# A change to a kernel

A Trainium2 kernel in raw Bass. Each change is traced through the code before it is run; then its result is given, and at the end why.

## The inputs

The reference program's inputs, by name, type and shape:

~~~text
L0_attn_x: float32 [8, 1024, 128]
L0_attn_W_in: float32 [512, 128]
L0_attn_conv_w: float32 [256, 4]
L0_attn_conv_b: float32 [256]
L0_attn_W_x: float32 [96, 256]
L0_attn_W_dt: float32 [256, 64]
L0_attn_b_dt: float32 [256]
L0_attn_A_log: float32 [256, 16]
L0_attn_Dp: float32 [256]
L0_attn_W_out: float32 [128, 256]
L0_ffn_Wqkv: float32 [384, 128]
L0_ffn_bqkv: float32 [384]
L0_ffn_Wo: float32 [128, 128]
L0_ffn_bo: float32 [128]
L0_ffn_g1: float32 [128]
L0_ffn_be1: float32 [128]
L0_ffn_g2: float32 [128]
L0_ffn_be2: float32 [128]
L0_ffn_Wg: float32 [8, 128]
L0_ffn_W1: float32 [8, 128, 512]
L0_ffn_b1: float32 [8, 512]
L0_ffn_W2: float32 [8, 512, 128]
L0_ffn_b2: float32 [8, 128]
~~~

## The kernel

This version passes the check below. Parts that the changes do not touch are left out, as marked.

~~~python
from contextlib import ExitStack
import concourse.bass as bass
from concourse import mybir
ALU = mybir.AluOpType
ACT = mybir.ActivationFunctionType
AX = mybir.AxisListType
F32 = mybir.dt.float32
BF16 = mybir.dt.bfloat16
I32 = mybir.dt.int32
P = 128
SEQS, LENGTH, D = 8, 1024, 128
DI, NST, RANK, TAPS = 256, 16, 64, 4
HEADS, HD, EXPERTS, DF = 4, 32, 8, 512
EPS = 1e-5
HALF = 512
# ... lines 16 to 22 left out
def mamba(nc, sem, carrier, banks, sel, ident, half_neg, x, w_in_t, per_channel, w_x_t, w_dt_t, w_out_t, x1, late_loads, s_late):
    ctx = ExitStack()
    def sb(name, shape, dt=F32):
        return ctx.enter_context(nc.sbuf_tensor(name, shape, dt))
    with ctx:
# ... lines 28 to 71 left out
        on = sb("on", [P, TT, D])
# ... lines 73 to 137 left out
        def _(sp):
            for dst, src in ((w_in[:, :], w_in_t),
# ... lines 140 to 144 left out
                sp.dma_start(dst, src).then_inc(s_w, 16)
            def load_x(f):
                sp.dma_start(xin[:, :, :], x_t[bass.ds(f, 1)].rearrange("o p t d -> (o p) t d")).then_inc(s_xin, 16)
            def store_x1(t):
                for j in range(TT):
                    sp.dma_start(x1_t[bass.ds(t, 1), j].rearrange("o a l d -> (o a) l d"),
                                 x1t[:, j, :]).then_inc(s_x1st, 16)
            def step(g):
                if not isinstance(g, int) or g + 2 < STEPS:
                    sp.wait_ge(s_xn, g + 2)
                    load_x(g + 2)
                if isinstance(g, int) and g == 0:
                    for dst, src in late_loads:
                        sp.dma_start(dst, src).then_inc(s_late, 16)
                else:
                    sp.wait_ge(s_x1, g)
                    store_x1(g - 1)
                sp.dma_start(xres[:, :, :], x_t[bass.ds(g, 1)].rearrange("o p t d -> (o p) t d")).then_inc(s_xres, 16)
            load_x(0)
            sp.wait_ge(s_xn, 1)
            load_x(1)
            step(0)
            with sp.Fori(1, STEPS - 2) as g:
                step(g)
            step(STEPS - 2)
            step(STEPS - 1)
            sp.wait_ge(s_x1, STEPS)
            store_x1(STEPS - 1)
            sp.wait_ge(s_x1st, 16 * TT * STEPS)
        @block.tensor
        def _(pe):
            def f_transpose(f):
                pe.wait_ge(s_xn, f + 1)
                if not isinstance(f, int) or f >= 1:
                    pe.wait_ge(s_sp, 2 * f)
                for t in range(TT):
                    mm = pe.transpose(m1[:, t * P:(t + 1) * P], xn[:, t, :], ident[:, :])
# ... lines 182 to 209 left out
            def spread(g, n):
# ... lines 211 to 217 left out
                pe.matmul(ps_b[n % 2][:, :], sel[:, n, :], rhs, start=True, stop=True).then_inc(s_brep, 1)
                if not early:
                    pe.wait_ge(s_cs, k - 1)
                pe.matmul(ps_c[n % 2][:, :], sel[:, NST + n, :], rhs, start=True, stop=True).then_inc(s_crep, 1)
# ... lines 222 to 271 left out
        def _(act):
            def f_xnT(f):
# ... lines 274 to 276 left out
                act.activation(xnT[:, :], m1[:, :], ACT.Copy).then_inc(s_xnT, 1)
            def f_xcp(f, c):
# ... lines 279 to 282 left out
                act.activation(xcp[:, c, TAPS - 1:], m1[:, :], ACT.Copy).then_inc(s_xcp, 1)
# ... lines 284 to 301 left out
            def f_split(f):
# ... lines 303 to 306 left out
                act.activation(bcf[0:32, :], m1[0:32, :], ACT.Copy).then_inc(s_hi, 1)
                if not isinstance(f, int) or f >= 1:
                    act.wait_ge(s_dt, 2 * f)
                act.activation(dlow[64:128, :], m1[64:128, :], ACT.Copy).then_inc(s_dlow, 1)
            def f_mid(f):
# ... lines 312 to 315 left out
                act.activation(mid0[:, :], res1[:, :], ACT.Copy).then_inc(s_mid, 1)
                act.activation(bcf[32:64, :], res1[:, :], ACT.Copy).then_inc(s_mid, 1)
# ... lines 318 to 338 left out
            def c_copy(g, n):
# ... lines 340 to 343 left out
                act.activation(crep[:, n % RING, :], ps_c[n % 2][:, :], ACT.Copy).then_inc(s_cs, 1)
# ... lines 345 to 366 left out
            act.activation(aneg[:, :, :], aneg[:, :, :], ACT.Copy, scale=-1.0).then_inc(s_aneg, 1)
# ... lines 368 to 374 left out
        def _(dve):
            def norm_stats(src, st, mean_var, s_bn, s_var, var_eps, count):
# ... lines 377 to 380 left out
                dve.sem_inc(carrier, 1)
# ... lines 382 to 386 left out
                dve.tensor_scalar(var_eps[:, :], mean_var[:, :, 1], EPS, None, ALU.add).then_inc(s_var, 1)
# ... lines 388 to 409 left out
            def f_tap(f, k):
                for c in range(CH):
# ... lines 412 to 415 left out
                    dve.scalar_tensor_tensor(out=cacc[:, c, :], in0=xcp[:, c, k:k + HALF], scalar=cw[:, c, k:k + 1],
                                             in1=cacc[:, c, :], op0=ALU.mult, op1=ALU.add).then_inc(s_tap, 1)
            def f_res(f):
# ... lines 419 to 423 left out
                dve.tensor_tensor(res1[:, :], m1[0:32, :], bcf[0:32, :], ALU.subtract).then_inc(s_res, 1)
            def f_lo(f):
                bcf = bcs[:, parity(f), :]
                dve.wait_ge(s_mid, 2 * f + 2)
                dve.tensor_tensor(bcf[64:96, :], res1[:, :], mid0[:, :], ALU.subtract).then_inc(s_bcs, 1)
            def f_delta(f):
# ... lines 430 to 433 left out
                dve.tensor_tensor(delta[:, parity(f), :, :], sp_abs[:, :, :], sp_relu[:, :, :], ALU.add).then_inc(s_delta, 1)
            def make_bx(g, n):
# ... lines 436 to 442 left out
                dve.tensor_tensor(bx[:, n % 2, :, :], u[:, parity(g), :, :], b, ALU.mult).then_inc(s_bx, 1)
            def scan(g, n):
# ... lines 445 to 450 left out
                for c in range(CH):
                    dve.tensor_tensor_scan(hbuf[:, n % RING, c, :], abuf[:, n % RING, c, :], bx[:, n % 2, c, :],
                                           hstate[:, bass.ds(g * (NST * CH) + n * CH + c, 1)],
                                           ALU.mult, ALU.add).then_inc(s_scan, 1)
# ... lines 455 to 459 left out
            def t_skip(t):
# ... lines 461 to 463 left out
                for c in range(CH):
                    dve.scalar_tensor_tensor(out=yd[:, c, :], in0=xc[:, parity(t), c, :], scalar=dpw[:, c:c + 1],
                                             in1=ps_y[c][:, :], op0=ALU.mult, op1=ALU.add).then_inc(s_yd, 1)
            def t_gate(t):
# ... lines 468 to 470 left out
                dve.tensor_tensor(yg[:, :, :], yd[:, :, :], zs[:, parity(t), :, :], ALU.mult).then_inc(s_yg, 1)
# ... lines 472 to 513 left out
            dve.memset(ccarry[:, 0:SEQS, :, :], 0.0).then_inc(s_consts, 1)
# ... lines 515 to 527 left out
        def _(pool):
            pool.memset(sel[:, :, :], 0.0).then_inc(s_sel0, 1)
            pool.memset(ident[:, :], 0.0).then_inc(s_sel0, 1)
# ... lines 531 to 533 left out
            for part in range(3):
# ... lines 535 to 537 left out
                pool.wait_ge(s_sel0, 3 + part)
            pool.sem_inc(s_sel, 1)
            def f_rstd(f):
                pool.wait_ge(s_fvar, f + 1)
                pool.tensor_tensor(rstd[:, :], vare[:, :], half_neg[:, :], ALU.pow).then_inc(s_frstd, 1)
            def f_u(f):
# ... lines 544 to 546 left out
                pool.tensor_tensor(u[:, parity(f), :, :], delta[:, parity(f), :, :], xc[:, parity(f), :, :], ALU.mult).then_inc(s_u, 1)
            def product(g, n):
# ... lines 549 to 554 left out
                pool.tensor_tensor(cm[:, n % RING, :, :], hbuf[:, n % RING, :, :], c, ALU.mult).then_inc(s_cm, 1)
            def t_rstd(t):
                pool.wait_ge(s_tvar, t + 1)
                pool.tensor_tensor(trstd[:, :], tvare[:, :], half_neg[:, :], ALU.pow).then_inc(s_trstd, 1)
            def t_add(t):
# ... lines 560 to 563 left out
                pool.tensor_tensor(x1t[:, :, :], on[:, :, :], xres[:, :, :], ALU.add).then_inc(s_x1, 1)
# ... lines 565 to 586 left out
POS = 16
CAP = SEQS * LENGTH + P
ROW = 2 * D + 1
QUADS = 18
TILES = 4 * QUADS
SCALE = HD ** -0.5
MASKED = -1e30
def attention(nc, sem, carrier, banks, ident, half_neg, w, shared, x1, routed):
    ctx = ExitStack()
    def sb(name, shape, dt=F32):
        return ctx.enter_context(nc.sbuf_tensor(name, shape, dt))
    with ctx:
        ps_s, ps_t, ps_o, ps_ot = banks[0:2], banks[2], banks[3], banks[4]
# ... lines 600 to 602 left out
        before = sb("before", [P, P], BF16)
# ... lines 604 to 626 left out
        rstd1 = sb("b_rstd1", [P, GT])
# ... lines 628 to 643 left out
        more = sb("more", [P, EXPERTS, SEQS * LENGTH // P])
        tiles = sb("tiles", [P, EXPERTS])
        tend = sb("tend", [P, EXPERTS])
        onesr = sb("onesr", [P, EXPERTS])
        full = sb("full", [P, TILES, EXPERTS])
        part = sb("part", [P, TILES, EXPERTS])
        te = sb("te", [P, TILES])
# ... lines 651 to 656 stand in the diff
        names = """masks_cleared masks_made kz_cleared xg_loaded0 xg_loaded1 b_stats b_variance b_rstd b_normed b_transposed
            xT_copied q_projected k_projected q_copied k_copied v_projected v_copied xb_ready scores max_found max_subtracted
# ... lines 659 to 665 stand in the diff
            return (j if isinstance(j, int) else j.guaranteed_mod_val) % 2
        def loads(j):
            return 8 * (j - parity(j)) + 16
        def past(j, n):
            if isinstance(j, int):
                return j >= n
            assert j.min_val >= n, "peel more groups"
            return True
# ... lines 674 to 683 left out
        def has(j):
            return not isinstance(j, int) or 0 <= j < GROUPS
        def lagged(part, j, i, lag):
            j, i = (j, i - lag) if i >= lag else (j - 1, i - lag + GT)
            if has(j):
                part(j, i)
        block = ctx.enter_context(nc.Block())
        @block.sync
        def _(sp):
            def load_x(j):
                if past(j, 2):
                    sp.wait_ge(S["b_normed"], j - 1)
                    sp.sem_inc(carrier, 1)
                    sp.wait_ge(S["b_stats"], 2 * (j - 1))
                    sp.sem_inc(carrier, 1)
                sp.dma_start(xg[:, parity(j), :, :], x1_g[bass.ds(j, 1)].rearrange("o p w d -> (o p) w d"))\
                  .then_inc(S[f"xg_loaded{parity(j)}"], 16)
            def load_pk(j):
                if past(j, 2):
                    sp.wait_ge(S[f"rows_scattered{parity(j)}"], 8 * GT * (j - parity(j)))
                    sp.sem_inc(carrier, 1)
# ... lines 705 to 713 left out
        def _(pe):
            def b_transpose(j):
# ... lines 716 to 718 left out
                if past(j, 4):
                    pe.wait_ge(S["yT_copied"], j - 3)
# ... lines 721 to 723 left out
            def project_q(j):
                pe.wait_ge(S["xT_copied"], j + 1)
                pe.matmul(ps_a[:, :], w["wqk"][:, 0:D], xT[:, :], start=True, stop=True).then_inc(S["q_projected"], 1)
            def project_k(j):
                pe.wait_ge(S["q_copied"], j + 1)
                pe.matmul(ps_a[:, :], w["wqk"][:, D:2 * D], xT[:, :], start=True, stop=True)\
                  .then_inc(S["k_projected"], 1)
# ... lines 731 to 765 left out
            def turn_o(j, i):
# ... lines 767 to 772 left out
            def project_o(j, i):
                pe.wait_ge(S["oT_copied"], j * GT + i + 1)
                if i == 0 and past(j, 1):
# ... lines 776 to 778 left out
            def turn_y(j):
                pe.wait_ge(S["y_ready"], j + 1)
                pe.wait_ge(S["v_copied"], at_most(j + 4, GROUPS))
                for w_ in range(GT):
                    mm = pe.transpose(ps_a[:, w_ * P:(w_ + 1) * P], pk[:, parity(j), w_, 0:D], ident[:, :])
                mm.then_inc(S["y_transposed"], 1)
            def logits(j):
                pe.wait_ge(S["yT_copied"], j + 1)
                if past(j, 1):
# ... lines 788 to 792 left out
            def ranks(j):
                pe.wait_ge(S["cum_ready"], j + 1)
                pe.matmul(ps_l[:, 64:64 + GT * EXPERTS], before[:, :], hot_h[:, :, :], start=True, stop=False)
                pe.matmul(ps_l[:, 64:64 + GT * EXPERTS], ones[:, :], cum_h[:, :, :], start=False, stop=True)\
# ... lines 797 to 804 stand in the diff
                        turn_y(j - 3)
                    if s == 1 and has(j - 3):
# ... lines 807 to 822 stand in the diff
            pe.wait_ge(S["dest_ready"], GROUPS)
            pe.matmul(ps_l[:, 0:EXPERTS], ones[:, :], cum_h[:, 0, :], start=True, stop=True)\
              .then_inc(S["counts_ready"], 1)
        @block.scalar
        def _(act):
            def copy_xT(j):
                act.wait_ge(S["b_transposed"], j + 1)
                if past(j, 1):
                    act.wait_ge(S["v_projected"], j)
                act.activation(xT[:, :], ps_a[:, :], ACT.Copy).then_inc(S["xT_copied"], 1)
            def copy_q(j):
                act.wait_ge(S["q_projected"], j + 1)
                if past(j, 2):
                    act.wait_ge(S["scores"], GT * (j - 1))
                act.activation(qT[:, parity(j), :], ps_a[:, :], ACT.Identity, bias=w["bqk"][:, 0:1])\
                   .then_inc(S["q_copied"], 1)
# ... lines 839 to 851 left out
            def copy_pT(j, i):
# ... lines 853 to 856 left out
                act.activation(pT[:, i % 2, :, :], ps_t[:, :].rearrange("p (h q) -> p h q", h=HEADS), ACT.Copy)\
                   .then_inc(S["pT_copied"], 1)
            def copy_oT(j, i):
# ... lines 860 to 863 left out
                act.activation(oT[:, i % 2, :], ps_ot[:, 0:P], ACT.Copy).then_inc(S["oT_copied"], 1)
            def copy_yT(j):
                act.wait_ge(S["y_transposed"], j + 1)
                if past(j, 1):
                    act.wait_ge(S["logits_ready"], j)
# ... lines 869 to 884 stand in the diff
            run_slots(slot, act)
        @block.vector
        def _(dve):
            def stats(src, st, mean_var, s_bn, s_var, var_eps, j):
# ... lines 889 to 892 left out
                dve.sem_inc(carrier, 1)
# ... lines 894 to 897 left out
                dve.tensor_scalar(var_eps[:, :], mean_var[:, :, 1], EPS, None, ALU.add).then_inc(s_var, 1)
# ... lines 899 to 901 left out
            def b_norm(j):
                dve.wait_ge(S["b_rstd"], j + 1)
                if past(j, 2):
                    dve.wait_ge(S["b_transposed"], j - 1)
                    dve.wait_ge(S["xb_ready"], j - 1)
                for t in range(GT):
                    i = dve.tensor_scalar(xn[:, parity(j), t, :], xg[:, parity(j), t, :], mv[:, t, 0:1],
                                          rstd[:, t:t + 1], ALU.subtract, ALU.mult)
                i.then_inc(S["b_normed"], 1)
            def copy_v(j):
# ... lines 912 to 915 left out
                dve.tensor_tensor(va[:, parity(j), :, :, 0:HD],
                                  ps_a[:, :].rearrange("p (w h e) -> p w h e", w=GT, h=HEADS),
                                  bias.broadcast_to([P, GT, HEADS, HD]), ALU.add).then_inc(S["v_copied"], 1)
            def less_max(j, i):
# ... lines 920 to 926 left out
                dve.tensor_tensor(sub[:, i % 2, :, :], sc, mx[:, i % 2, :].unsqueeze(2).broadcast_to([P, HEADS, P]),
                                  ALU.subtract).then_inc(S["max_subtracted"], 1)
# ... lines 929 to 939 left out
            def residual(j):
# ... lines 941 to 944 left out
                dve.tensor_tensor(r1[:, :, :], ps_p[:, :].rearrange("p (w d) -> p w d", w=GT), xb[:, parity(j), :, :],
                                  ALU.add).then_inc(S["r1_ready"], 1)
# ... lines 947 to 956 left out
            def choose(j):
                lg = ps_l[:, 0:GT * EXPERTS].rearrange("p (w e) -> p w e", w=GT)
                chain, c = S["route_chain"], 5
# ... lines 960 to 962 left out
                dve.tensor_reduce(lmax[:, :], lg, AX.X, ALU.max).then_inc(chain, 1)
                dve.wait_ge(chain, c * j + 1)
                dve.tensor_tensor(eq[:, :, :], lg, lmax[:, :].unsqueeze(2).broadcast_to([P, GT, EXPERTS]), ALU.is_equal)\
                   .then_inc(chain, 1)
                dve.wait_ge(chain, c * j + 2)
                order = shared["order"][:, :].unsqueeze(1).broadcast_to([P, GT, EXPERTS])
                dve.tensor_tensor(eqr[:, :, :], eq[:, :, :], order, ALU.mult).then_inc(chain, 1)
                dve.wait_ge(chain, c * j + 3)
                dve.tensor_reduce(rmax[:, :], eqr[:, :, :], AX.X, ALU.max).then_inc(chain, 1)
                dve.wait_ge(chain, c * j + 4)
                dve.tensor_tensor(hot[:, :, :], eqr[:, :, :], rmax[:, :].unsqueeze(2).broadcast_to([P, GT, EXPERTS]),
                                  ALU.is_equal).then_inc(chain, 1)
                dve.wait_ge(chain, c * j + 5)
# ... lines 976 to 987 left out
            def place(j):
# ... lines 989 to 995 left out
                dve.tensor_tensor(pose[:, :, :], pose[:, :, :], hot[:, :, :], ALU.mult).then_inc(S["row_ids"], 1)
                dve.wait_ge(S["row_ids"], 5 * j + 2)
                dve.tensor_reduce(dest[:, :], pose[:, :, :], AX.X, ALU.add).then_inc(S["row_ids"], 1)
                dve.wait_ge(S["row_ids"], 5 * j + 3)
                if past(j, 2):
                    dve.wait_ge(S[f"rows_scattered{parity(j)}"], 8 * GT * (j - parity(j)))
                dve.tensor_copy(desti[:, parity(j), :], dest[:, :]).then_inc(S["row_ids"], 1)
                dve.tensor_copy(pk[:, parity(j), :, 2 * D].bitcast(I32), shared["ids"][:, bass.ds(j * GT, GT)])\
# ... lines 1004 to 1006 left out
            def slot(j):
                for s in range(GT):
                    if has(j):
                        less_max(j, s)
                    if s == 0 and has(j + 1):
                        b_stats(j + 1)
                    if s == 0 and has(j - 2):
                        residual(j - 2)
                    if s == 1 and has(j + 1):
                        b_norm(j + 1)
                    if s == 1 and has(j - 3):
                        choose(j - 3)
                    if s == 2 and has(j - 2):
                        norm1(j - 2)
                    if s == 3 and has(j - 3):
                        place(j - 3)
# ... lines 1023 to 1028 stand in the diff
            dve.memset(kz[:, 1, :, :, :], 0.0).then_inc(S["kz_cleared"], 1)
            dve.wait_ge(S["kz_cleared"], 1)
            run_slots(slot, dve)
            chain = S["table_chain"]
            steps = [0]
            def link(i):
                steps[0] += 1
                i.then_inc(chain, 1)
                dve.wait_ge(chain, steps[0])
# ... lines 1038 to 1041 left out
            dve.wait_ge(S["counts_ready"], 1)
            link(dve.tensor_copy(cnt[:, :], ps_l[:, 0:EXPERTS]))
            link(dve.tensor_tensor(padf[:, 0:EXPERTS], cnt[:, :], shared["pad"][:, 0:EXPERTS], ALU.add))
            link(dve.tensor_copy(padf[:, EXPERTS:], shared["pad"][:, EXPERTS:EXPERTS + 1]))
            dve.tensor_copy(padi[:, :], padf[:, :]).then_inc(S["pad_indices"], 1)
            n128 = SEQS * LENGTH // P
            link(dve.tensor_tensor(more[:, :, :], cnt[:, :].unsqueeze(2).broadcast_to([P, EXPERTS, n128]),
                                   shared["multiples"][:, :].unsqueeze(1).broadcast_to([P, EXPERTS, n128]), ALU.is_gt))
            link(dve.tensor_reduce(tiles[:, :], more[:, :, :], AX.X, ALU.add))
            link(dve.tensor_tensor_scan(tend[:, :], onesr[:, :], tiles[:, :], 0.0, ALU.mult, ALU.add))
            index = shared["index"][:, :].unsqueeze(2).broadcast_to([P, TILES, EXPERTS])
            link(dve.tensor_tensor(full[:, :, :], tend[:, :].unsqueeze(1).broadcast_to([P, TILES, EXPERTS]), index,
                                   ALU.is_le))
            link(dve.tensor_reduce(te[:, :], full[:, :, :], AX.X, ALU.add))
            link(dve.tensor_tensor(part[:, :, :], full[:, :, :],
                                   tiles[:, :].unsqueeze(1).broadcast_to([P, TILES, EXPERTS]), ALU.mult))
            link(dve.tensor_reduce(tfirst[:, :], part[:, :, :], AX.X, ALU.add))
            link(dve.tensor_tensor(trow[:, :], shared["index"][:, :], tfirst[:, :], ALU.subtract))
            link(dve.tensor_scalar(live[:, :], te[:, :], float(EXPERTS), float(P), ALU.is_lt, ALU.mult))
            link(dve.tensor_tensor(trow[:, :], trow[:, :], live[:, :], ALU.mult))
            link(dve.scalar_tensor_tensor(out=trow[:, :], in0=te[:, :], scalar=float(CAP), in1=trow[:, :],
                                          op0=ALU.mult, op1=ALU.add))
# ... lines 1064 to 1069 stand in the diff
            pool.memset(mask_r[:, :, :], MASKED).then_inc(S["masks_cleared"], 1)
            pool.memset(before[:, :], 1.0).then_inc(S["masks_cleared"], 1)
            pool.memset(ones[:, :], 1.0).then_inc(S["masks_made"], 1)
            pool.wait_ge(S["masks_cleared"], 3)
            v = mask_l[:, :].rearrange("p (a l) -> p a l", l=POS)
# ... lines 1075 to 1082 left out
            pool.memset(padrow[:, 0:2 * D], 0.0).then_inc(S["pad_row"], 1)
            pool.tensor_copy(padrow[:, 2 * D:].bitcast(I32), shared["ids"][:, GT * GROUPS:]).then_inc(S["pad_row"], 1)
            def root(out, var_eps, s_var, s_out, j):
                pool.wait_ge(s_var, j + 1)
                pool.tensor_tensor(out[:, :], var_eps[:, :], half_neg[:, :], ALU.pow).then_inc(s_out, 1)
            def row(i):
                return w["rows"][:, i, :].unsqueeze(1).broadcast_to([P, GT, D])
            def with_bias(j):
                pool.wait_ge(S["b_normed"], j + 1)
                if past(j, 2):
                    pool.wait_ge(S["r1_ready"], j - 1)
                pool.tensor_tensor(xb[:, parity(j), :, :], xn[:, parity(j), :, :], row(1), ALU.add)\
                    .then_inc(S["xb_ready"], 1)
            def scale_y(j):
# ... lines 1097 to 1099 left out
                pool.tensor_tensor(yg[:, :, :], yn[:, :, :], row(2), ALU.mult).then_inc(S["y_scaled"], 1)
# ... lines 1101 to 1103 left out
                pool.tensor_tensor(pk[:, parity(j), :, 0:D], yg[:, :, :], row(3), ALU.add).then_inc(S["y_ready"], 1)
            def scatter(j):
                pool.wait_ge(S["dest_ready"], j + 1)
                pool.wait_ge(S[f"pk_x1_loaded{parity(j)}"], loads(j))
                pool.wait_ge(S["y_ready"], j + 1)
                pool.sem_inc(carrier, 1)
                for t in range(GT):
                    pool.indirect_dma_start(
                        out=routed[:, :], out_offset=bass.IndirectOffsetOnAxis(ap=desti[:, parity(j), t:t + 1], axis=0),
                        in_=pk[:, parity(j), t, :], in_offset=None).then_inc(S[f"rows_scattered{parity(j)}"], 16)
            def slot(j):
                if has(j + 1):
                    root(rstd, vare, S["b_variance"], S["b_rstd"], j + 1)
                if has(j - 2):
                    root(rstd1, vare1, S["r1_variance"], S["r1_rstd"], j - 2)
                if has(j):
                    with_bias(j)
                if has(j - 2):
                    scale_y(j - 2)
                if has(j - 3):
                    scatter(j - 3)
            run_slots(slot, pool)
            pool.wait_ge(S["pad_indices"], 1)
            pool.wait_ge(S["pad_row"], 2)
            for e in range(EXPERTS + 1):
                pool.indirect_dma_start(
                    out=routed[:, :], out_offset=bass.IndirectOffsetOnAxis(ap=padi[:, e:e + 1], axis=0),
                    in_=padrow[:, :], in_offset=None).then_inc(S["pad_scattered"], 16)
# ... lines 1132 to 1138 stand in the diff
        return ctx.enter_context(nc.sbuf_tensor(name, shape, dt))
    with ctx:
        ps_yt, ps_h, ps_t, ps_f = banks[0:2], banks[2:4], banks[4:6], banks[6:8]
        rows = sb("rows", [P, SLOTS, 4, ROW])
# ... lines 1143 to 1152 stand in the diff
        z3 = sb("z3", [P, 4, D])
        z4 = sb("z4", [P, 4, D])
        res = sb("res", [P, 2, 4, D])
        stat = [sb(f"d_stat{i}", [P, 4, 6]) for i in range(2)]
# ... lines 1157 to 1165 stand in the diff
                return q % n
            assert q.out_of_modulus % n == 0
            return q.guaranteed_mod_val % n
        def past(q, n):
            if isinstance(q, int):
                return q >= n
            assert q.min_val >= n, "peel more quads"
            return True
        def run_slots(slot, engine):
            for q in range(SLOTS):
                slot(q)
# ... lines 1177 to 1183 stand in the diff
            if isinstance(q, int) and not 0 <= q < QUADS:
                return None
            return q, i
        block = ctx.enter_context(nc.Block())
        @block.sync
# ... lines 1189 to 1195 stand in the diff
                                          max_val=EXPERTS * CAP)
                    sp.dma_start(rows[:, fixed(q, SLOTS), i, :], routed[bass.ds(first, P), :])\
                      .then_inc(S[f"rows_loaded{fixed(q, SLOTS)}"], 16)
# ... lines 1199 to 1208 stand in the diff
                tile = q * 4 + i
                if i == 0:
                    s = fixed(q, SLOTS)
                    pe.wait_ge(S[f"rows_loaded{s}"], (q - s) // SLOTS * 64 + 64)
                if not isinstance(q, int) or tile >= 2:
                    pe.wait_ge(S["yT_copied"], tile - 1)
                pe.transpose(ps_yt[i % 2][:, 0:P], rows[:, fixed(q, SLOTS), i, 0:D], ident[:, :])\
                  .then_inc(S["y_transposed"], 1)
            def expert_of(tile):
                return pe.value_load(shared["tile_expert"][0:1, bass.ds(tile, 1)], min_val=0, max_val=EXPERTS - 1)
            def hidden(q, i):
# ... lines 1220 to 1223 left out
                pe.matmul(ps_h[i % 2][:, :], sel[:, bass.ds(e, 1), :].rearrange("p o m -> p (o m)"), bparts[:, 0:DF],
                          start=True, stop=False)
                pe.wait_ge(S["yT_copied"], tile + 1)
                pe.matmul(ps_h[i % 2][:, :], yT[:, i % 2, :], w["w1"][:, bass.ds(e, 1), :].rearrange("p o f -> p (o f)"),
                          start=False, stop=True).then_inc(S["hidden_summed"], 1)
            def turn_h(q, i):
                tile = q * 4 + i
                pe.wait_ge(S["hidden_ready"], tile + 1)
                if not isinstance(q, int) or tile >= 2:
                    pe.wait_ge(S["hT_copied"], tile - 1)
                for k in range(DF // P):
                    mm = pe.transpose(ps_t[i % 2][:, k * P:(k + 1) * P], hid[:, i % 2, k * P:(k + 1) * P], ident[:, :])
                mm.then_inc(S["hidden_transposed"], 1)
            def outward(q, i):
                tile = q * 4 + i
                e = expert_of(tile)
                if i == 0 and past(q, 2):
                    pe.wait_ge(S["z0_ready"], q - 1)
                dst = ps_f[fixed(q, 2)][:, i * D:(i + 1) * D]
                pe.matmul(dst, sel[:, bass.ds(e, 1), :].rearrange("p o m -> p (o m)"), bparts[:, DF:], start=True,
                          stop=False)
                pe.wait_ge(S["hT_copied"], tile + 1)
                for k in range(DF // P):
                    mm = pe.matmul(dst, hT[:, i % 2, k, :],
                                   w["w2"][:, bass.ds(e, 1), k, :].rearrange("p o d -> p (o d)"),
                                   start=False, stop=k == DF // P - 1)
                mm.then_inc(S["expert_summed"], 1)
            def slot(q):
                for i in range(4):
                    for lag, part in enumerate((turn_y, hidden, turn_h, outward)):
# ... lines 1254 to 1261 stand in the diff
            def copy_yT(q, i):
                tile = q * 4 + i
                act.wait_ge(S["y_transposed"], tile + 1)
                if not isinstance(q, int) or tile >= 2:
                    act.wait_ge(S["hidden_summed"], tile - 1)
                act.activation(yT[:, i % 2, :], ps_yt[i % 2][:, 0:P], ACT.Copy).then_inc(S["yT_copied"], 1)
            def relu(q, i):
                tile = q * 4 + i
                act.wait_ge(S["hidden_summed"], tile + 1)
# ... lines 1271 to 1306 stand in the diff
                    i = dve.bn_stats(stat[n][:, t, :], src[:, t, :])
                i.then_inc(s_bn, 1)
                dve.wait_ge(s_bn, 2 * q + 1)
                dve.sem_inc(carrier, 1)
                for t in range(4):
# ... lines 1312 to 1314 left out
                dve.tensor_scalar(vare[n][:, :], mv[n][:, :, 1], EPS, None, ALU.add).then_inc(S[f"variance{n}"], 1)
            def norm(dst, src, n, q, done):
                dve.wait_ge(S[f"rstd{n}"], q + 1)
                for t in range(4):
                    i = dve.tensor_scalar(dst[:, t, :], src[:, t, :], mv[n][:, t, 0:1], rstd[n][:, t:t + 1],
                                          ALU.subtract, ALU.mult)
                i.then_inc(S[done], 1)
            def add_y(q):
                dve.wait_ge(S["expert_summed"], 4 * (q + 1))
                if past(q, 1):
                    dve.wait_ge(S["z1_ready"], q)
                dve.tensor_tensor(z0[:, :, :], ps_f[fixed(q, 2)][:, :].rearrange("p (t d) -> p t d", t=4),
                                  rows[:, fixed(q, SLOTS), :, 0:D], ALU.add).then_inc(S["z0_ready"], 1)
                dve.wait_ge(S["z0_ready"], q + 1)
                stats(z0, 0, q)
            def norm2(q):
# ... lines 1331 to 1336 stand in the diff
            def norm3(q):
                if past(q, 1):
                    dve.wait_ge(S["res_ready"], q)
                norm(z4, z3, 1, q, "z4_ready")
            def quad(q):
# ... lines 1342 to 1398 stand in the diff
def build(nc, x, w_in_t, per_channel, w_x_t, w_dt_t, w_out_t, wqkv_t, bqk, wo_t, wg_t, rows, biases, w1, w2,
          consts, ids, out):
    x1 = nc.dram_tensor("x1_rows", [SEQS * LENGTH, D], F32, kind="Internal").ap()
    routed = nc.dram_tensor("routed", [EXPERTS * CAP + P, ROW], F32, kind="Internal").ap()
    with ExitStack() as ctx:
        def sb(name, shape, dt=F32):
            return ctx.enter_context(nc.sbuf_tensor(name, shape, dt))
        def sem(name):
            return ctx.enter_context(nc.semaphore(name))
        banks = [ctx.enter_context(nc.psum_tensor(f"bank{i}", [P, 512], F32)) for i in range(8)]
        sel = sb("sel", [96, 2 * NST, P], BF16)
        ident = sb("ident", [P, P])
# ... lines 1411 to 1417 stand in the diff
                         "tile_expert": sb("tile_expert", [1, TILES], I32)}
        for name, n in TABLE:
            shared[name] = table[:, at:at + n]
# ... lines 1421 to 1434 stand in the diff
    import numpy as np
    import concourse.bacc as bacc
    from concourse.bass_utils import run_bass_kernel_spmd
    a = {k: np.asarray(v) for k, v in inputs.items()}
# ... lines 1439 to 1443 left out
    cols = {"order": np.tile(EXPERTS - np.arange(EXPERTS), (P, 1)),
            "region": np.tile(CAP * np.arange(EXPERTS), (P, 1)),
            "pad": p[:, None] + CAP * np.arange(EXPERTS + 1)[None, :],
            "multiples": np.tile(P * np.arange(SEQS * LENGTH // P), (P, 1)),
            "index": np.tile(np.arange(TILES), (P, 1))}
    consts = np.concatenate([cols[name] for name, _ in TABLE], 1).astype(np.float32)
    tile, half = np.divmod(np.arange(GROUPS * GT), 2)
    ids = (p[:, None] // POS) * LENGTH + p[:, None] % POS + half[None, :] * HALF + tile[None, :] * POS
    ids = np.concatenate([ids, np.full((P, 1), 1 << 20)], 1).astype(np.int32)
    arrays = {
        "x": a["L0_attn_x"].reshape(SEQS, 2, HALF, D).transpose(1, 0, 2, 3).reshape(-1, D),
# ... lines 1455 to 1477 left out
~~~

## The check

Each version is built for the chip and then run in the instruction-level simulator with its race detector on. The run must end, and the outputs must be finite and agree with the reference within bounds. A version can fail by a data race, a semaphore race, a deadlock, NaN or inf, wrong values, a read of memory that it has not written, or a refusal by the build. The simulator fills memory that was never written with NaN and refuses most reads of bytes that still belong to an earlier tile.

## Change 1, to the kernel above

~~~diff
--- before.py
+++ after.py
@@ -651,6 +651,8 @@
         tfirst = sb("tfirst", [P, TILES])
         trow = sb("trow", [P, TILES])
         live = sb("live", [P, TILES])
+        bres = sb("bias_residual", [EXPERTS, DF + D])
+        bmid = sb("bias_mid", [EXPERTS, DF + D], BF16)
         padrow = sb("padrow", [P, ROW])
         padi = sb("padi", [P, EXPERTS + 1], I32)
         padf = sb("padf", [P, EXPERTS + 1])
@@ -659,7 +661,7 @@
             probs_ready probs_transposed pT_copied values_summed sums_inverted o_ready o_transposed oT_copied
             attn_projected r1_ready r1_stats r1_variance r1_rstd r1_normed y_scaled y_ready pk_x1_loaded0 pk_x1_loaded1 y_transposed
             yT_copied logits_ready route_chain one_hot cum_ready ranks_counted dest_ready row_ids rows_scattered0 rows_scattered1
-            counts_ready table_chain pad_indices pad_row pad_scattered"""
+            counts_ready bias_chain table_chain pad_indices pad_row pad_scattered"""
         S = {n: sem("B_" + n) for n in names.split()}
         x1_g = x1.rearrange("(j w p) d -> j p w d", w=GT, p=P)
         def parity(j):
@@ -797,8 +799,6 @@
                   .then_inc(S["ranks_counted"], 1)
             def slot(j):
                 for s in range(GT):
-                    if s == 2 and has(j + 1):
-                        project_q(j + 1)
                     if has(j):
                         scores(j, s)
                     if s == 0 and has(j - 3):
@@ -807,16 +807,18 @@
                         logits(j - 3)
                     lagged(turn_probs, j, s, 1)
                     if s == 2 and has(j + 1):
-                        project_k(j + 1)
+                        project_q(j + 1)
                     if s == 2 and has(j - 3):
                         ranks(j - 3)
                     lagged(sum_values, j, s, 2)
+                    lagged(turn_o, j, s, 3)
+                    lagged(project_o, j, s, 4)
                     if s == 3 and has(j + 1):
                         project_v(j + 1)
-                    lagged(turn_o, j, s, 3)
-                    lagged(project_o, j, s, 4)
                     if s == 1 and has(j + 1):
                         b_transpose(j + 1)
+                    if s == 2 and has(j + 1):
+                        project_k(j + 1)
             pe.wait_ge(S["masks_made"], 4)
             run_slots(slot, pe)
             pe.wait_ge(S["cum_ready"], GROUPS + 1)
@@ -869,16 +871,16 @@
                 act.activation(yT[:, :], ps_a[:, :], ACT.Copy).then_inc(S["yT_copied"], 1)
             def slot(j):
                 for s in range(GT):
-                    if s == 2 and has(j + 1):
-                        copy_q(j + 1)
                     if has(j):
                         exponent(j, s)
                     if s == 0 and has(j - 3):
                         copy_yT(j - 3)
                     lagged(copy_pT, j, s, 1)
                     if s == 2 and has(j + 1):
+                        copy_q(j + 1)
+                    lagged(copy_oT, j, s, 3)
+                    if s == 2 and has(j + 1):
                         copy_k(j + 1)
-                    lagged(copy_oT, j, s, 3)
                     if s == 1 and has(j + 1):
                         copy_xT(j + 1)
             act.wait_ge(S["kz_cleared"], 1)
@@ -1023,6 +1025,8 @@
                     lagged(norm_o, j, s, 2)
                     if s == 3 and has(j + 1):
                         copy_v(j + 1)
+            dve.memset(w["bias_parts"][:, :], 0.0).then_inc(S["bias_chain"], 1)
+            dve.wait_ge(S["bias_chain"], 1)
             dve.memset(cum[:, 0, :], 0.0)
             dve.memset(va[:, :, :, :, HD:HD + 1], 1.0)
             dve.memset(kz[:, 0, :, :, :], 0.0)
@@ -1064,6 +1068,16 @@
             link(dve.tensor_copy(shared["tile_row"][:, :], trow[0:1, :]))
             link(dve.tensor_scalar(te[:, :], te[:, :], float(EXPERTS - 1), None, ALU.min))
             link(dve.tensor_copy(shared["tile_expert"][:, :], te[0:1, :]))
+            bf, bparts, chain = w["biases"], w["bias_parts"], S["bias_chain"]
+            dve.tensor_copy(bparts[0:EXPERTS, :], bf[:, :]).then_inc(chain, 1)
+            dve.wait_ge(chain, 2)
+            dve.tensor_tensor(bres[:, :], bf[:, :], bparts[0:EXPERTS, :], ALU.subtract).then_inc(chain, 1)
+            dve.wait_ge(chain, 3)
+            dve.tensor_copy(bmid[:, :], bres[:, :]).then_inc(chain, 1)
+            dve.tensor_copy(bparts[32:32 + EXPERTS, :], bres[:, :]).then_inc(chain, 1)
+            dve.wait_ge(chain, 5)
+            dve.tensor_tensor(bparts[64:64 + EXPERTS, :], bres[:, :], bmid[:, :], ALU.subtract).then_inc(chain, 1)
+            dve.wait_ge(chain, 6)
         @block.gpsimd
         def _(pool):
             pool.memset(mask_l[:, :], 0.0).then_inc(S["masks_cleared"], 1)
@@ -1132,7 +1146,7 @@
             pool.wait_ge(S["pad_scattered"], 16 * (EXPERTS + 1))
             for i in range(2):
                 pool.wait_ge(S[f"rows_scattered{i}"], 8 * GT * GROUPS)
-def experts(nc, sem, carrier, banks, sel, ident, half_neg, w, shared, s_late, n_late, routed, out):
+def experts(nc, sem, banks, sel, ident, half_neg, w, shared, carrier, routed, out):
     ctx = ExitStack()
     SLOTS = 4
     def sb(name, shape, dt=F32):
@@ -1143,10 +1157,7 @@
         yT = sb("d_yT", [P, 2, P])
         hid = sb("hid", [P, 2, DF])
         hT = sb("hT", [P, 2, DF // P, P])
-        bf = sb("bf", [96, DF + D])
-        bres = sb("bres", [EXPERTS, DF + D])
-        bmid = sb("bmid", [EXPERTS, DF + D], BF16)
-        bparts = sb("bparts", [96, DF + D], BF16)
+        bparts = w["bias_parts"]
         z0 = sb("z0", [P, 4, D])
         z1 = sb("z1", [P, 4, D])
         z2 = sb("z2", [P, 4, D])
@@ -1157,9 +1168,10 @@
         mv = [sb(f"d_mv{i}", [P, 4, 2]) for i in range(2)]
         vare = [sb(f"d_vare{i}", [P, 4]) for i in range(2)]
         rstd = [sb(f"d_rstd{i}", [P, 4]) for i in range(2)]
-        names = """bias_loaded bias_cleared bias_chain bias_split rows_loaded0 rows_loaded1 rows_loaded2 rows_loaded3 y_transposed yT_copied hidden_summed
+        names = """rows_loaded0 rows_loaded1 rows_loaded2 rows_loaded3 y_transposed yT_copied hidden_summed
             hidden_ready hidden_transposed hT_copied expert_summed z0_ready stats0 stats1 variance0 variance1
-            rstd0 rstd1 z1_ready z2_ready z3_ready z4_ready res_ready out_scattered"""
+            rstd0 rstd1 z1_ready z2_ready z3_ready z4_ready res_ready
+            out_scattered0 out_scattered1"""
         S = {n: sem("D_" + n) for n in names.split()}
         def fixed(q, n):
             if isinstance(q, int):
@@ -1177,7 +1189,7 @@
             with engine.Fori(1, QUADS // SLOTS) as turn:
                 for i in range(SLOTS):
                     slot(turn * SLOTS + i)
-            for q in range(QUADS // SLOTS * SLOTS, QUADS + 2):
+            for q in range(QUADS // SLOTS * SLOTS, QUADS + 3):
                 slot(q)
         def lagged(q, i, lag):
             q, i = (q, i - lag) if i >= lag else (q - 1, i - lag + 4)
@@ -1189,7 +1201,8 @@
         def _(sp):
             def load(q):
                 if past(q, SLOTS):
-                    sp.wait_ge(S["out_scattered"], 64 * (q - SLOTS + 1))
+                    s = fixed(q, 2)
+                    sp.wait_ge(S[f"out_scattered{s}"], 32 * (q - s) - 64)
                     sp.sem_inc(carrier, 1)
                 for i in range(4):
                     first = sp.value_load(shared["tile_row"][0:1, bass.ds(q * 4 + i, 1)], min_val=0,
@@ -1199,10 +1212,10 @@
             def slot(q):
                 if not isinstance(q, int) or q + 1 < QUADS:
                     load(q + 1)
-            sp.dma_start(bf[0:EXPERTS, :], w["biases"]).then_inc(S["bias_loaded"], 16)
             load(0)
             run_slots(slot, sp)
-            sp.wait_ge(S["out_scattered"], 64 * QUADS)
+            for s in range(2):
+                sp.wait_ge(S[f"out_scattered{s}"], 32 * QUADS)
         @block.tensor
         def _(pe):
             def turn_y(q, i):
@@ -1254,8 +1267,6 @@
                         at = lagged(q, i, lag)
                         if at:
                             part(*at)
-            pe.wait_ge(S["bias_split"], 1)
-            pe.wait_ge(s_late, 16 * n_late)
             run_slots(slot, pe)
         @block.scalar
         def _(act):
@@ -1271,36 +1282,22 @@
                 if not isinstance(q, int) or tile >= 2:
                     act.wait_ge(S["hidden_transposed"], tile - 1)
                 act.activation(hid[:, i % 2, :], ps_h[i % 2][:, :], ACT.Relu).then_inc(S["hidden_ready"], 1)
+            def copy_hT(q, i):
+                tile = q * 4 + i
+                act.wait_ge(S["hidden_transposed"], tile + 1)
+                if not isinstance(q, int) or tile >= 2:
+                    act.wait_ge(S["expert_summed"], tile - 1)
+                act.activation(hT[:, i % 2, :, :], ps_t[i % 2][:, :].rearrange("p (k t) -> p k t", t=P), ACT.Copy)\
+                   .then_inc(S["hT_copied"], 1)
             def slot(q):
                 for i in range(4):
-                    for lag, part in ((0, copy_yT), (1, relu)):
+                    for lag, part in ((0, copy_yT), (1, relu), (2, copy_hT)):
                         at = lagged(q, i, lag)
                         if at:
                             part(*at)
             run_slots(slot, act)
         @block.vector
         def _(dve):
-            def split_biases():
-                chain = S["bias_chain"]
-                dve.memset(bparts[:, :], 0.0).then_inc(S["bias_cleared"], 1)
-                dve.wait_ge(S["bias_cleared"], 1)
-                dve.wait_ge(S["bias_loaded"], 16)
-                dve.tensor_copy(bparts[0:EXPERTS, :], bf[0:EXPERTS, :]).then_inc(chain, 1)
-                dve.wait_ge(chain, 1)
-                dve.tensor_tensor(bres[:, :], bf[0:EXPERTS, :], bparts[0:EXPERTS, :], ALU.subtract).then_inc(chain, 1)
-                dve.wait_ge(chain, 2)
-                dve.tensor_copy(bmid[:, :], bres[:, :]).then_inc(chain, 1)
-                dve.tensor_copy(bparts[32:32 + EXPERTS, :], bres[:, :]).then_inc(chain, 1)
-                dve.wait_ge(chain, 4)
-                dve.tensor_tensor(bparts[64:64 + EXPERTS, :], bres[:, :], bmid[:, :], ALU.subtract)\
-                   .then_inc(S["bias_split"], 1)
-            def copy_hT(q, i):
-                tile = q * 4 + i
-                dve.wait_ge(S["hidden_transposed"], tile + 1)
-                if not isinstance(q, int) or tile >= 2:
-                    dve.wait_ge(S["expert_summed"], tile - 1)
-                dve.tensor_copy(hT[:, i % 2, :, :], ps_t[i % 2][:, :].rearrange("p (k t) -> p k t", t=P))\
-                   .then_inc(S["hT_copied"], 1)
             def stats(src, n, q):
                 s_bn = S[f"stats{n}"]
                 for t in range(4):
@@ -1331,6 +1328,17 @@
                 if past(q, 1):
                     dve.wait_ge(S["z2_ready"], q)
                 norm(z1, z0, 0, q, "z1_ready")
+            def row(i):
+                return w["rows"][:, i, :].unsqueeze(1).broadcast_to([P, 4, D])
+            def affine(q):
+                dve.wait_ge(S["z1_ready"], q + 1)
+                if past(q, 1):
+                    dve.wait_ge(S["z3_ready"], q)
+                dve.tensor_tensor(z2[:, :, :], z1[:, :, :], row(4), ALU.mult).then_inc(S["z2_ready"], 1)
+                dve.wait_ge(S["z2_ready"], q + 1)
+                if past(q, 1):
+                    dve.wait_ge(S["z4_ready"], q)
+                dve.tensor_tensor(z3[:, :, :], z2[:, :, :], row(5), ALU.add).then_inc(S["z3_ready"], 1)
             def stats2(q):
                 dve.wait_ge(S["z3_ready"], q + 1)
                 stats(z3, 1, q)
@@ -1342,57 +1350,47 @@
                 return not isinstance(q, int) or 0 <= q < QUADS
             def slot(q):
                 for i in range(4):
-                    at = lagged(q, i, 2)
-                    if at:
-                        copy_hT(*at)
-                    if i == 3 and quad(q - 1):
-                        add_y(q - 1)
                     if i == 0 and quad(q - 2):
                         norm2(q - 2)
+                        affine(q - 2)
                     if i == 1 and quad(q - 2):
                         stats2(q - 2)
                     if i == 2 and quad(q - 2):
                         norm3(q - 2)
-            split_biases()
+                    if i == 3 and quad(q - 1):
+                        add_y(q - 1)
             run_slots(slot, dve)
         @block.gpsimd
         def _(pool):
             def root(n, q):
                 pool.wait_ge(S[f"variance{n}"], q + 1)
                 pool.tensor_tensor(rstd[n][:, :], vare[n][:, :], half_neg[:, :], ALU.pow).then_inc(S[f"rstd{n}"], 1)
-            def affine(q):
-                def row(i):
-                    return w["rows"][:, i, :].unsqueeze(1).broadcast_to([P, 4, D])
-                pool.wait_ge(S["z1_ready"], q + 1)
-                if past(q, 1):
-                    pool.wait_ge(S["z3_ready"], q)
-                pool.tensor_tensor(z2[:, :, :], z1[:, :, :], row(4), ALU.mult).then_inc(S["z2_ready"], 1)
-                pool.wait_ge(S["z2_ready"], q + 1)
-                if past(q, 1):
-                    pool.wait_ge(S["z4_ready"], q)
-                pool.tensor_tensor(z3[:, :, :], z2[:, :, :], row(5), ALU.add).then_inc(S["z3_ready"], 1)
-            def finish(q):
+            def add_x1(q):
                 par = fixed(q, SLOTS)
                 pool.wait_ge(S["z4_ready"], q + 1)
-                if past(q, 1):
-                    pool.wait_ge(S["out_scattered"], 64 * q)
-                pool.tensor_tensor(res[:, 0, :, :], z4[:, :, :], rows[:, par, :, D:2 * D], ALU.add)\
+                if past(q, 2):
+                    s = fixed(q, 2)
+                    pool.wait_ge(S[f"out_scattered{s}"], 32 * (q - s))
+                pool.tensor_tensor(res[:, fixed(q, 2), :, :], z4[:, :, :], rows[:, par, :, D:2 * D], ALU.add)\
                     .then_inc(S["res_ready"], 1)
+            def scatter(q):
+                par = fixed(q, SLOTS)
                 pool.wait_ge(S["res_ready"], q + 1)
                 pool.sem_inc(carrier, 1)
                 for i in range(4):
                     pool.indirect_dma_start(
                         out=out[:, :],
                         out_offset=bass.IndirectOffsetOnAxis(ap=rows[:, par, i, 2 * D:].bitcast(I32), axis=0),
-                        in_=res[:, 0, i, :], in_offset=None, bounds_check=SEQS * LENGTH - 1, oob_is_err=False)\
-                        .then_inc(S["out_scattered"], 16)
+                        in_=res[:, fixed(q, 2), i, :], in_offset=None, bounds_check=SEQS * LENGTH - 1,
+                        oob_is_err=False).then_inc(S[f"out_scattered{fixed(q, 2)}"], 16)
             def quad(q):
                 return not isinstance(q, int) or 0 <= q < QUADS
             def slot(q):
+                if quad(q - 3):
+                    scatter(q - 3)
                 if quad(q - 2):
-                    affine(q - 2)
                     root(1, q - 2)
-                    finish(q - 2)
+                    add_x1(q - 2)
                 if quad(q - 1):
                     root(0, q - 1)
             run_slots(slot, pool)
@@ -1411,7 +1409,8 @@
         half_neg = sb("half_neg", [P, 4])
         w = {"wqk": sb("w_qkv", [P, 3 * D]), "bqk": sb("b_qk", [P, 2]), "wo": sb("w_o", [P, D]),
              "wg": sb("w_g", [P, EXPERTS]), "rows": sb("row_params", [P, 6, D]),
-             "w1": sb("w_1", [P, EXPERTS, DF]), "w2": sb("w_2", [P, EXPERTS, DF // P, D]), "biases": biases}
+             "w1": sb("w_1", [P, EXPERTS, DF]), "w2": sb("w_2", [P, EXPERTS, DF // P, D]),
+             "biases": sb("biases", [EXPERTS, DF + D]), "bias_parts": sb("bias_parts", [96, DF + D], BF16)}
         table = sb("table", [P, consts.shape[1]])
         idt = sb("idt", [P, ids.shape[1]], I32)
         at, shared = 0, {"ids": idt, "tile_row": sb("tile_row", [1, TILES], I32),
@@ -1421,14 +1420,14 @@
             at += n
         late = [(w["wqk"][:, :], wqkv_t), (w["bqk"][:, :], bqk), (w["wo"][:, :], wo_t), (w["wg"][:, :], wg_t),
                 (w["rows"][:, :, :].rearrange("p i d -> p (i d)"), rows.partition_broadcast(P)),
-                (table[:, :], consts), (idt[:, :], ids),
+                (table[:, :], consts), (idt[:, :], ids), (w["biases"][:, :], biases),
                 (w["w1"][:, :, :], w1.rearrange("e p f -> p e f")),
                 (w["w2"][:, :, :, :], w2.rearrange("e (k p) d -> p e k d", p=P))]
         carrier = sem("waits_carried")
         s_late = sem("late_weights_loaded")
         mamba(nc, sem, carrier, banks, sel, ident, half_neg, x, w_in_t, per_channel, w_x_t, w_dt_t, w_out_t, x1, late, s_late)
         attention(nc, sem, carrier, banks, ident, half_neg, w, shared, x1, routed)
-        experts(nc, sem, carrier, banks, sel, ident, half_neg, w, shared, s_late, len(late), routed, out)
+        experts(nc, sem, banks, sel, ident, half_neg, w, shared, carrier, routed, out)
 TABLE = (("order", EXPERTS), ("region", EXPERTS), ("pad", EXPERTS + 1), ("multiples", SEQS * LENGTH // P),
          ("index", TILES))
 def kernel(**inputs):
~~~

### Trace

**1. The hunks, in order.**
- Attention buffers: adds `bres` [8,640] F32 and `bmid` [8,640] BF16.
- Attention semaphores: adds `bias_chain`.
- PE slot: `project_q` moves after `turn_probs`, `project_k` to the end of s==2, and `project_v` after `turn_o`/`project_o`.
- ACT slot: `copy_q` moves after `copy_pT`, and `copy_oT` now stands between `copy_q` and `copy_k`.
- DVE: clears `w["bias_parts"]` at the start and splits the biases at the end.
- Experts signature and buffers: `bf`, `bres`, `bmid` and the local `bparts` go; `bparts = w["bias_parts"]`.
- Experts semaphores: four bias semaphores go, and `out_scattered` becomes two.
- The slot tail runs to `QUADS + 3`, and SP's waits are rewritten.
- PE loses its waits on `bias_split` and `s_late`.
- `copy_hT` moves from DVE to ACT, and `affine` from Pool to DVE.
- `finish` splits into `add_x1` (lag 2) and `scatter` (lag 3), with `res` in two halves.
- Build: `biases` and `bias_parts` are persistent, and a tenth late load is added.

**2. Attention order of `ps_a`.** Could the move close a cycle? In slot j at s=2:
- PE runs scores(j,2), turn_probs(j,1), project_q(j+1), ranks, sum_values(j,0), turn_o(j-1,3), project_o(j-1,2), project_k(j+1).
- ACT runs exponent(j,2), copy_pT(j,1), copy_q(j+1), copy_oT(j-1,3), copy_k(j+1).

project_q needs `xT_copied` j+2, given by copy_xT(j+1) at the end of s=1. project_k needs `q_copied` j+2, and copy_q stands before copy_oT. copy_oT(j-1,3) needs turn_o(j-1,3), which precedes project_k on PE. turn_o(j-1,3) needs norm_o(j-1,3), which DVE runs at s=1. project_o(j-1,2) needs copy_oT(j-1,2), at ACT s=1. Every edge points backward.

**3. s=3, and the ends.** PE runs scores(j,3), turn_probs(j,2), sum_values(j,1), turn_o(j,0), project_o(j-1,3), project_v(j+1). DVE's norm_o(j,0) is at s=2. norm_o(j,1) needs sum_values(j,1), already issued before project_v, and copy_v comes after norm_o. copy_oT(j-1,3) was at ACT s=2, so project_o(j-1,3) can go. For group 0 in the slot before it, only b_transpose, q, k and v run, in that same order. `ps_a` is handed over by `pe.wait_ge(S["q_copied"], j + 1)` before k. The waits in project_v and copy_k are left out, but the q, k, v sequence is unchanged. copy_q's `scores` wait, `GT * (j - 1)`, for group j+1 is 4j, already past by slot j.

**4. Bias split.** Does the count hold? The memset gives 1 and is waited on. The first copy gives 2, the subtract 3, two copies 4 and 5 with a wait for 5, and the last subtract 6 with a wait for 6. All increments come from DVE and each wait asks for everything issued. Rows 8-31, 40-63 and 72-95 of `bparts` are zero from the memset, so K=96 reads nothing unwritten. Start partitions are 0, 32 and 64, and both inputs of each subtract start at 0.

**5. The name `chain`.** `link` closes over `chain`, which is now rebound. Every `link(...)` call stands above the rebinding, and `choose` has its own local. Harmless.

**6. Late loads.** `w["biases"]` is written by a late DMA on `s_late`. Who waits for it once PE's wait is gone? Attention takes no `s_late`, yet reads `w["wqk"]`, the table and `w["rows"]`, so in the passing code the completion is established before attention, on lines left out of `mamba`. A wait for part of the count would not be sound: the Trainium skill's DMA page says that in-flight DMAs sharing a semaphore can fill each other's count. `mamba` is handed the whole `late_loads` list, from which a total of 160 can be formed. The deciding line is not printed, so some risk remains.

**7. `out_scattered` values.** load(q) needs quad q-4 finished. Quads of parity s up to q-4 number (q-4-s)/2+1, times 64 is 32(q-s)-64, as coded. q=4: 64, quad 0. q=5: s=1, 64, quad 1. q=17: 448, seven odd quads, 1 to 13. At the end 32·18 = 576 = 9·64 for each parity.

**8. Can mixed increments meet these waits?** scatter(q) follows add_x1(q), which waits for 32(q-s), that is, all earlier scatters of that parity. So no two quads of one parity are in flight together. That same wait protects `res[:, q%2]` from overwrite. `scatter` waits `res_ready` q+1 before its DMAs read `res`. Offsets and x1 columns in `rows` stay until SP's wait on that quad's scatter. Two quads may now write `out` at once, but their live token ids are distinct, and padding ids of 1<<20 fall to `bounds_check`.

**9. Pool, DVE and SP cycle.** In slot q Pool runs scatter(q-3), root(1,q-2), add_x1(q-2), root(0,q-1). DVE runs norm2 and affine(q-2), stats2(q-2), norm3(q-2), add_y(q-1). root(1) needs stats2, add_x1 needs norm3, and root(0) needs add_y, all in matching order. norm3 needs root(1,q-2) and `res_ready` q-2, from the previous slot. load(q+1) needs scatter(q-3), the first thing in Pool's slot q, whose result was ready in slot q-1. No cycle. The first loop trip has q=4: add_x1 gets minimum 2, satisfying `past(q, 2)`. The tail ends at q=20, scatter(17); all other parts are filtered out.

**10. DVE buffers.** z1 is guarded by `z2_ready`, z2 by `z3_ready`, z3 by `z4_ready`, z4 by `res_ready`. affine waits `z1_ready` q+1 and `z2_ready` q+1 before its reads, so same-engine read-after-write is covered. mv[1] is rewritten only after `z4_ready` q, now waited for by DVE itself. rstd[1] is then rewritten after `variance1`, hence after norm3(q-1).

**11. `copy_hT` on ACT.** At step t ACT runs copy_yT(t), relu(t-1), copy_hT(t-2); PE runs turn_y(t), hidden(t-1), turn_h(t-2), outward(t-3). copy_hT(t-2) needs turn_h(t-2), which needs relu(t-2) from step t-1. Its hT slot needs outward(t-4), PE step t-1. outward(t-3) needs copy_hT(t-3), ACT step t-1. Before tile 2 the guards are skipped. An ACT read of PSUM into SBUF is legal, and `hT_copied` keeps PE off that bank.

**12. Space and semaphores.** The persistent gain is 2560+1280 = 3840 bytes per partition; attention grows by 7680; experts lose 7680 locally. The totals cannot be formed from printed lines. Semaphores net two fewer. The `experts(...)` call matches its new signature.

**13. Weighing.** No printed line produces a fault. The riskiest new access is DVE's read of `w["biases"]`, resting on the unprinted late-load wait; the riskiest reuse is `res`, closed by `pool.wait_ge(S[f"out_scattered{s}"], 32 * (q - s))`. The remaining doubts are unseen space and that unseen wait. The forecast is that it passes.

Verdict before the run: it passes the check (chance of passing: 82 in 100).

### Result

The version failed with a semaphore race.

~~~text
SemaphoreRace: The program ends on core 0 but no engine of the core is ordered after these semaphore increments. Wait for each on core 0 before the program ends (a plain Pool drain also waits for Pool's own DMAs):
  semaphore $101 late_weights_loaded: SP (I-70) (incremented it to 128), SP (I-71) (incremented it to 144), SP (I-72) (incremented it to 160)
~~~

## Trying a fix

The message says no engine is ordered after `s_late` reaching 128, 144 and 160. `late` now holds ten loads; the eighth, ninth and tenth are `biases`, `w1` and `w2`. The deleted `pe.wait_ge(s_late, 16 * n_late)` in `experts` was the only printed wait for the total, and nothing printed replaces it. The message does not name the increments of the first seven. So no engine is ordered after the completion increments of the loads of `w["biases"]`, `w["w1"]` and `w["w2"]`. The repair tried here supplies one wait for all ten, before `attention` begins. The end of SP's program in `mamba` has `s_late` and `late_loads` at hand; restoring only PE's wait would come after the bias split.

~~~diff
--- before.py
+++ after.py
@@ -172,4 +172,5 @@
             store_x1(STEPS - 1)
             sp.wait_ge(s_x1st, 16 * TT * STEPS)
+            sp.wait_ge(s_late, 16 * len(late_loads))
         @block.tensor
         def _(pe):
~~~

SP waits for 160, the sum of all ten loads, so all three named increments gain a waiter. SP issued these loads in `step(0)`, so the wait cannot deadlock. The close of the block should carry the order to DVE and PE, as `experts` already relies on for `tile_row`, written by DVE and read by SP. No space or count changes. A left-out partial wait or a fault hidden behind the final check remains possible, but passing is likely. Chance of passing: 87 in 100.

The patched version passed the check.

The run confirms that SP's wait for 160 removes the semaphore race; the patched version was not run on a chip. The patch cures the fault, but it waits earlier than the message asks, which is before the program ends. A wait for 160 on DVE before the bias split, with `s_late` handed to `attention`, would come later (not run). So the try's "before `attention` begins" is not a must for the three loads that the message names; whether the first seven are soundly awaited there depends on left-out lines.

## Why change 1 failed

A DMA's data may be read only by work ordered after its completion, and the check wants an engine ordered after every DMA's increments before the program ends. Before the change, PE's wait in `experts` asked for the total of nine loads, and the biases had a separate wait on `bias_loaded`. The change deletes both waits and puts the biases on `s_late` as a tenth load, so nothing is ordered after the increments to 128, 144 and 160.

By the Trainium skill's DMA page, only the full completion count shows that data has landed. The failing version waits for no such count for `biases`, `w1` and `w2`; the loads issued in step 0 likely land long before use (not run).

The trace in hindsight. Step 6 reached the right place and closed it wrongly. It assumed that a completion wait for all late loads already stood in `mamba`, because `attention` reads `w["wqk"]`, the table and `w["rows"]` without taking `s_late`. That argument covers at most the first seven entries of `late`. It says nothing of `w1` and `w2`, which only `experts` reads, nor of `biases`, whose load is new on `s_late`.

Two printed facts pointed the other way. The passing kernel handed `s_late, n_late` to `experts` just for PE's wait. SP's printed stream in `mamba` ends at `sp.wait_ge(s_x1st, 16 * TT * STEPS)`, with no wait on `s_late`, and no hunk adds one.

That `mamba` receives the whole list shows only that a total could be formed; its printed use is to issue the loads. Step 13's "No printed line produces a fault" fails with this. The counts of steps 4 and 7, and the semaphore and byte counts of step 12, hold on recount (the 7680 for `attention` includes the persistent 3840).

To carry over. When a change deletes the wait for a DMA semaphore or adds a load to it, list each load on that semaphore with its first reader, find what orders that reader after the load, and find what orders an engine after the full new count before the program ends, such as a remaining wait for it; a wait inferred for some loads need not cover the rest.
